# A change to a kernel

A Trainium2 kernel in raw Bass. Each change is traced through the code before it is run; then its result is given, and at the end why.

## The inputs

From the reference program:

~~~python
kernel_name = 'mk_prb_d1_jaxref_r8_b80a78'
~~~

The reference program's inputs, by name, type and shape:

~~~text
L0_attn_x: float32 [2, 2048, 128]
L0_attn_W_spin: float32 [128, 128]
L0_attn_b_spin: float32 [128]
L0_attn_W_global: float32 [128, 128]
L0_attn_W_J: float32 [128, 128]
L0_attn_beta: float32 [1]
L0_ffn_Wg: float32 [16, 128]
L0_ffn_bg: float32 [16]
L0_ffn_Wgu: float32 [16, 128, 256]
L0_ffn_bgu: float32 [16, 256]
L0_ffn_Wd: float32 [16, 128, 128]
L0_ffn_bd: float32 [16, 128]
~~~

## The kernel

This version passes the check below. Parts that the changes do not touch are left out, as marked.

~~~python
from contextlib import ExitStack
import concourse.bass as bass
from concourse import mybir
F32 = mybir.dt.float32
F32R = mybir.dt.float32r
BF16 = mybir.dt.bfloat16
U32 = mybir.dt.uint32
I32 = mybir.dt.int32
ALU = mybir.AluOpType
ACT = mybir.ActivationFunctionType
AX = mybir.AxisListType
P = 128
# ... lines 13 to 15 left out
def build(nc, x, W_spin, b_spin, W_global, W_J, beta, Wg, bg, Wgu, bgu, Wd, bd, out):
    NB, N, D = x.shape
    NE, _, F2 = Wgu.shape
    F = F2 // 2
    assert D == P and F == P and N == 2048 and NB == 2 and NE == 16
    TB = N // P
    NT = NB * TB
    CB = TB // 4
    NCH = NT // 4
    NSB = NCH
    STEPS = NSB * TB
    NSLOT_TILES = 2 * NT + NE
    NG = NSLOT_TILES // 4
    WC = F2 + D
    AC = D + NE
    SCALE = 1.0 / float(D) ** 0.5
    BIG = 3.0e38
    LAG = 2
    RING = 4
    MOE_AT = 5 * TB - 4
# ... lines 36 to 39 left out
    b_d = nc.dram_tensor("b_d", [NE, 2 * D], F32, kind="Internal").ap()
# ... lines 41 to 44 left out
    with ExitStack() as ctx:
# ... lines 46 to 54 left out
        xn = sb("xn", [P, NT, D])
# ... lines 56 to 59 left out
        (late,), (rows1,) = over((("late", [P, 2 * TB * D], F32),), (("rows1", [P, 2, TB, D], F32R),))
        (yr, gy), (rows0,) = over((("yr", [P, 2, 4, 2 * D], F32), ("gy", [P, 2, 4, 2 * D], F32)),
                                  (("rows0", [P, 2, TB, D], F32R),))
        rows = [rows0, rows1]
        gq = sb("gq", [P, 3, 2, 512], F32R)
        sl = sb("sl", [P, NT, AC])
        field, logit = sl[:, :, 0:D], sl[:, :, D:AC]
        (w3_st,), (ph,) = over((("w3_st", [P, 4, P], F32),), (("ph", [P, RING, 512], F32R),))
        (wg_f,), (pl,) = over((("wg_f", [NE, P], F32),), (("pl", [P, RING, 512], F32R),))
        (_, w_f), (w2,) = over((("w_pad", [P, NE, WC], F32), ("w_f", [P, NE, WC], F32)), (("w2", [P, 2, NE, WC], F32R),))
# ... lines 70 to 74 left out
        bd_hl = [b_rows[0:NE, 0], b_rows[0:NE, 1]]
# ... lines 76 to 85 left out
        AE = sb("AE", [P, NB, D + 2])
# ... lines 87 to 89 left out
        stats = sb("stats", [P, NT, 6])
        mv = sb("mv", [P, NT, 2])
        rstd = sb("rstd", [P, NT])
        shift = sb("shift", [P, NT])
        epsc = sb("epsc", [P, 1])
        nhalf = sb("nhalf", [P, 4])
        xsum = sb("xsum", [P, NB, CB + 1])
        mx4 = sb("mx4", [P, 4, 4])
        rden = sb("rden", [P, 4])
        w_slot = sb("w_slot", [P, NG, 4])
        warm = sb("warm", [P, 1])
        iot = sb("iot", [P, NSLOT_TILES], I32)
        mk = sb("mk", [P, 8, NT])
        w12 = sb("w12", [P, 2, NT])
        posu = sb("posu", [P, 2, NT], U32)
        ends = sb("ends", [P, NE])
        tiles_i = sb("tiles_i", [P, NE], I32)
# ... lines 107 to 109 left out
        cols_of = sb("cols_of", [1, NG, 4], I32)
        b_st = th[0:NE, 0:WC]
        ohb = xs[:, 1].rearrange("p a d -> p (a d)").bitcast(BF16)[:, 0:NT * NE]
        mean_bc = wglT
        wgu0 = late[:].rearrange("p (e n) -> p e n", e=NE)
        bufs = [late[:, 512 * k:512 * k + 512] for k in range(8)]
        KEY, OH1, OH2, TOT, INC, RANK = (w.rearrange("p (t e) -> p t e", t=NT) for w in bufs[0:6])
        MASK = bufs[6].rearrange("p (e t) -> p e t", e=NE)
        small = bufs[7][:, 0:5 * NE].rearrange("p (k e) -> p k e", e=NE)
        count_of = small[0:NSLOT_TILES, 2, 0:1]
        rev, j128 = bufs[7][:, 5 * NE:6 * NE], bufs[7][:, 6 * NE:6 * NE + NT]
# ... lines 121 to 124 left out
        PS = ctx.enter_context(nc.psum_tensor("PS", [P, 8, 512], F32))
        S = PS[:, 0:3]
        E = PS[:, 3]
        MX = PS[:, 4:6]
        O = PS[:, 6:8]
        T = MX
        ld_x = [sem(f"ld_x{c}") for c in range(NCH)]
        ld_w, ld_g, ld_o = sem("ld_w"), sem("ld_g"), sem("ld_o")
        ld_b, ld_e, ld_e0 = sem("ld_b"), sem("ld_e"), sem("ld_e0")
        consts, route_consts, zeroed = sem("consts"), sem("route_consts"), sem("zeroed")
# ... lines 135 to 137 left out
        xn_ready = [sem(f"xn_ready{c}") for c in range(NCH)]
# ... lines 139 to 146 left out
        e_fill, e_free = sem("e_fill"), sem("e_free")
        mean_in, mean_ready, o_kept = sem("mean_in"), sem("mean_ready"), sem("o_kept")
        tanh_ready, part_kept = sem("tanh_ready"), sem("part_kept")
        wfold, w_row, w_hi, w_lo = sem("wfold"), sem("w_row"), sem("w_hi"), sem("w_lo")
# ... lines 151 to 153 left out
        dlt, exp_dlt, share = sem("dlt"), sem("exp_dlt"), sem("share")
        oh_ready, routed, eid_ready, route_done = sem("oh_ready"), sem("routed"), sem("eid_ready"), sem("route_done")
        scat = [[sem(f"scat0_{q}") for q in range(4)], [sem("scat1")]]
        weights_in, w_kept, ones_in = sem("weights_in"), sem("w_kept"), sem("ones_in")
        route_dve, route_pool = sem("route_dve"), sem("route_pool")
        xg_in = [sem("xg_in0"), sem("xg_in1")]
        y_out = [sem("y_out0"), sem("y_out1")]
        t_fill, t_hi, t_lo = sem("t_fill"), sem("t_hi"), sem("t_lo")
        gu_done, y_done = sem("gu_done"), sem("y_done")
        gate_ready, up_ready, ga_ready = sem("gate_ready"), sem("up_ready"), sem("ga_ready")
        th_ready, au_ready, y_ready, y_last = sem("th_ready"), sem("au_ready"), sem("y_ready"), sem("y_last")
        gat = [sem(f"gat{k}") for k in range(NSB - 1)]
        gat_last, gat_half = sem("gat_last"), [sem("gat_half0"), sem("gat_half1")]
        x_added, both_added, parts_added, fin_ready = sem("x_added"), sem("both_added"), sem("parts_added"), sem("fin_ready")
        stored = [sem(f"stored{k}") for k in range(NSB)]
# ... lines 169 to 175 stand in the diff
        WEIGHT_LO_AT = {**{28 + n: (n,) for n in range(4)}, **{40 + n: (n,) for n in range(4, 8)},
                        **{60 + n: (8 + 2 * n, 9 + 2 * n) for n in range(4)}}
        def field_at(i):
            k, r = divmod(i - 24, TB)
            return (k, r // 2) if k >= 0 and r in (0, 2) and k != 7 else None
        def query_at(i):
            if i in (4 * TB - 1, 4 * TB + 12):
                return 6 if i == 4 * TB - 1 else None
            return i // TB + 2 if i % TB == 12 and i // TB + 2 < NSB else None
        s_order = [("T", 0), ("T", 1), ("T", 2), ("G", 0), ("T", 3), ("G", 1)]
        e_order = [("S", 0, h) for h in range(8)]
        for i in range(STEPS):
            s_order.append(("X", i))
# ... lines 189 to 192 left out
            for use in SPIN_AT.get(i, ()):
                e_order.append(("S", *use))
            if i in GLOBAL_AT:
                e_order.append(("M", GLOBAL_AT[i]))
            if i in COUNT_AT:
                e_order.append(("R", COUNT_AT[i]))
# ... lines 199 to 202 left out
        e_no = {u: n for n, u in enumerate(e_order)}
        def e_at(use):
            return O[:, 1] if use[0] == "S" and use[2] % 2 else E
        def e_before(use):
            n = e_no[use]
            odd = [use[0] == "S" and use[2] % 2 for use in e_order[:n + 1]]
# ... lines 209 to 215 left out
        def gated_fill(g):
            return g + NG if isinstance(g, int) and g >= NG - 3 else 2 * g + 4
        def bc(ap, shape, at):
            return ap.unsqueeze(at).broadcast_to(shape)
# ... lines 220 to 223 left out
        def _(sp):
            with nc.allow_non_contiguous_dma(reason="small vectors"):
# ... lines 226 to 233 left out
                sp.dma_start(w3_st[0:NE, 3], Wg).then_inc(ld_g, 16)
# ... lines 235 to 239 left out
                for c in range(CB, NCH):
                    load_x(c)
                sp.dma_start(b_st[:, 0:F2], bgu).then_inc(ld_b, 16)
                sp.dma_start(b_st[:, F2:WC], bd).then_inc(ld_b, 16)
                sp.dma_start(w_f[:, :, 0:F2], Wgu.rearrange("e k n -> k e n")).then_inc(ld_e, 16)
                sp.dma_start(wgu0, Wgu[:, 0].partition_broadcast(P)).then_inc(ld_e0, 16)
                sp.dma_start(w_f[:, :, F2:WC], Wd.rearrange("e k n -> k e n")).then_inc(ld_e, 16)
                sp.wait_ge(consts, 10)
                sp.dma_start(
                    slots_x.rearrange("(p r) d -> p (r d)", p=P).rearrange("p (a n) -> p a n", n=4 * D),
                    bc(xs[:, 0].rearrange("p a d -> p (a d)"), [P, NSLOT_TILES // 4, 4 * D], 1)).then_inc(zeroed, 16)
                sp.wait_ge(b_one, 1)
                sp.wait_ge(wfold, 4)
                sp.dma_start(w_f[0:1, :, 0:F2], b_st[:, 0:F2]).then_inc(w_row, 16)
                sp.wait_ge(bd_hi, 1)
                sp.wait_ge(bd_lo, 1)
                sp.dma_start(b_d.rearrange("e (s n) -> e s n", s=2), b_rows[0:NE].bitcast(F32)).then_inc(bd_kept, 16)
# ... lines 257 to 262 left out
                sp.wait_ge(e_fill, e_no["R", 1] + 1)
# ... lines 264 to 272 left out
                def bias_in(g, u):
                    if not (isinstance(g, int) and g < 2):
                        sp.wait_ge(y_done, 2 * g - 2)
# ... lines 276 to 281 left out
                for s in scat[0]:
                    sp.wait_ge(s, 16 * NT // 4)
                sp.wait_ge(scat[1][0], 16 * NT)
                sp.wait_ge(s_fill, s_no["X", CB * TB - 1] + 1)
                for u in range(2):
                    sp.dma_start(xy[:, u], slots_x_v[:, 4 * u:4 * u + 4]).then_inc(xg_in[u], 16)
                def rows_in(g, u):
                    sp.wait_ge(t_fill, rows_fill(g) + 1)
                    sp.dma_start(xy[:, u], slots_x_v[:, bass.ds(4 * g + 8, 4)]).then_inc(xg_in[u], 16)
                def results_out(g, u):
# ... lines 292 to 298 stand in the diff
                for g in range(4):
                    rows_in(g, g % 2)
                with sp.Fori(1, NG // 2 - 2) as j:
                    rows_in(2 * j + 2, 0)
                    results_out(2 * j, 0)
                    bias_in(2 * j, 0)
                    rows_in(2 * j + 3, 1)
                    results_out(2 * j + 1, 1)
                    bias_in(2 * j + 1, 1)
                for g in range(NG - 4, NG + 2):
                    results_out(g, g % 2)
                    if g < NG:
# ... lines 311 to 324 left out
        def _(pool):
# ... lines 326 to 346 left out
            g.iota(pidx[:], [[0, 1]], base=0, channel_multiplier=1).then_inc(route_consts, 1)
            def rows_hi(c):
                g.tensor_copy(rows[c // CB][:, 0, 4 * (c % CB):4 * (c % CB) + 4], xn[:, 4 * c:4 * c + 4]).then_inc(row_h[c // CB], 1)
            def rows_lo(c):
                b, t = c // CB, 4 * (c % CB)
                g.tensor_tensor(rows[b][:, 1, t:t + 4], xn[:, 4 * c:4 * c + 4], rows[b][:, 0, t:t + 4].bitcast(F32),
                                ALU.subtract).then_inc(row_l[b], 1)
# ... lines 354 to 357 left out
            def scales(c):
                n, q = c - CB, slice(4 * c, 4 * c + 4)
                pool.wait_ge(dev_in, c + 1)
                g.tensor_scalar(mv[:, q, 1], mv[:, q, 1], EPS, None, ALU.add).then_inc(var_up, 1)
                g.tensor_scalar(mv[:, q, 0], mv[:, q, 0], -1.0, None, ALU.mult).then_inc(var_up, 1)
                pool.wait_ge(var_up, 2 * n + 2)
                g.tensor_tensor(rstd[:, q], mv[:, q, 1], nhalf[:], ALU.pow).then_inc(root, 1)
                pool.wait_ge(root, n + 1)
                g.tensor_tensor(shift[:, q], mv[:, q, 0], rstd[:, q], ALU.mult).then_inc(scale_ready, 1)
            for c in range(CB):
                pool.wait_ge(xn_ready[c], 1)
            pool.wait_ge(consts, 14)
            rows_of(0)
            rows_of(1)
# ... lines 372 to 378 stand in the diff
                    for t in range(4 * c, 4 * c + 4):
# ... lines 380 to 413 stand in the diff
            pool.wait_ge(s_hi, s_no["T", NCH - 1] + 1)
            for c in range(2):
                if c:
                    pool.wait_ge(eid_ready, 1)
                    pool.wait_ge(bd_kept, 16)
                    pool.indirect_dma_start(b_rows[:].rearrange("t s n -> t (s n)").bitcast(F32), None, b_d,
                                            bass.IndirectOffsetOnAxis(ap=eid_u[0:NSLOT_TILES], axis=0)).then_inc(b_found, 16)
# ... lines 421 to 424 left out
                pool.wait_ge(share, 3)
                for q in range(4):
                    if c:
                        pool.wait_ge(scat[0][q], 16 * NT // 4)
                    part = slice(q * NT // 4, (q + 1) * NT // 4)
# ... lines 430 to 434 left out
            def weights_out(n):
                u = n % 2
                pool.wait_ge(xg_in[u], 16 * (n // 2 + 1))
                g.tensor_copy(w_slot[:, n], xy[:, u, :, 0]).then_inc(w_kept, 1)
# ... lines 439 to 442 left out
            for n in range(NG):
                u = n % 2
                if n + 2 < NG:
# ... lines 446 to 448 left out
                g.tensor_tensor(gu_sb[:, u, 1], gu_sb[:, u, 1], gu_sb[:, u, 0], ALU.mult).then_inc(au_ready, 1)
            pool.wait_ge(y_out[0], 16 * (NG // 2))
            pool.wait_ge(y_out[1], 16 * (NG // 2))
# ... lines 452 to 462 left out
        def _(pe):
# ... lines 464 to 468 left out
            def s_bank(*use):
# ... lines 470 to 472 left out
                return S[:, n % 3]
            def e_bank(*use):
                if e_before(use):
                    pe.wait_ge(e_free, e_before(use))
# ... lines 477 to 490 left out
            turn(O[:, 0, 0:P], spinT[:], ident[:])
            turn(O[:, 0, P:P + NE], wg_f[:], ident[0:NE, 0:NE])
            turn(O[:, 0, 2 * P:3 * P], w3_st[:, 2], ident[:]).then_inc(turned_w, 1)
            mm(O[:, 1, 0:P], w3_st[:, 1], spinT[:], start=True, stop=True).then_inc(bend_fill, 1)
# ... lines 495 to 518 left out
            def idle_products(n):
                for _ in range(n):
                    mm(O[:, 1, P:2 * P], ident[:], ident[:], start=True, stop=True)
# ... lines 522 to 524 left out
            mm(O[:, 1, P:2 * P], spinT[:], bend[:], start=True, stop=True)
            mm(O[:, 1, 2 * P:3 * P], spinT[:], wglT[:], start=True, stop=True).then_inc(h_fill, 1)
# ... lines 527 to 533 left out
            def spins_and_logits(b, h):
                o = e_bank("S", b, h)
                pe.wait_ge(s_lo, s_no["T", CB * b + h // 2] + 1)
                for a in range(2):
                    t = 2 * h + a
                    tok = slice(t * P, (t + 1) * P)
# ... lines 540 to 557 left out
            def score(i):
                k, j = divmod(i, TB)
                b = k // CB
                o = s_bank("X", i)
                if MOE_AT <= i < MOE_AT + 3:
                    pe.wait_ge(up_ready, NG if s_no["X", i] % 3 == 2 else NG - 1)
                if j == 0:
                    pe.wait_ge(cr_done, k + 1)
                    if b and k == CB:
                        pe.wait_ge(s_lo, s_no["T", NCH - 1] + 1)
                three(o, xT[b][:, 0, j * P:(j + 1) * P], xT[b][:, 1, j * P:(j + 1) * P],
                      gq[:, k % 3, 0], gq[:, k % 3, 1]).then_inc(s_fill, 1)
            def values(i):
                k, j = divmod(i, TB)
                b = k // CB
# ... lines 573 to 581 stand in the diff
                    pe.wait_ge(row_l[1], CB)
                    pe.wait_ge(row_c, 1)
                pe.wait_ge(s_lo, s_no["X", i] + 1)
                m = three(O[:, k % 2], rows[b][:, 0, j], rows[b][:, 1, j], ph[:, i % RING], pl[:, i % RING],
                          start=j == 0 or i == MOE_AT, stop=j == TB - 1 or i == MOE_AT - 1)
                m.then_inc(pv_done, 1)
            def global_row(b):
                o = e_bank("M", b)
                pe.wait_ge(mean_ready, b + 1)
# ... lines 591 to 597 stand in the diff
                    pe.wait_ge(cr_done, NSB)
                o = MX[:, 0] if (k, h) == (7, 1) else e_bank("F", k, h)
                b = k // CB
                pe.wait_ge(o_kept, k + 1 + (k == 7 and h))
                pe.wait_ge(e_free, e_no["M", b] + 1)
                for a in range(2):
                    w, q = D + 2, slice((2 * h + a) * P, (2 * h + a + 1) * P)
                    if k == MOE_AT // TB:
                        mm(o[:, a * w:(a + 1) * w], oT_part[:, q], AE[:, b], start=True, stop=False)
                    m = mm(o[:, a * w:(a + 1) * w], oT[:, q], AE[:, b], start=k != MOE_AT // TB, stop=True)
                m.then_inc(e_fill, 1)
            def step(i):
                k, j = divmod(i, TB)
# ... lines 611 to 623 left out
                if i in (MOE_AT - 2, MOE_AT - 1):
                    pe.wait_ge(mx_free, 16 * (MOE_AT // TB + 1) + 15 + i % 2)
# ... lines 626 to 630 left out
                if i in COUNT_AT:
                    count_pairs(COUNT_AT[i])
# ... lines 633 to 638 left out
            def experts_of(g):
                _, columns = nc.values_load_multi_w_load_instructions(
                    cols_of[:, g], engines=(mybir.EngineType.PE,), min_val=0, max_val=(NE - 1) * WC,
                    skip_runtime_bounds_check_because="the chip's own list of experts")
                return columns
            def gate_up(u, columns):
                xh, xl = slotT[u]
                for a, e in enumerate(columns):
                    cols = bass.ds(e, F2)
                    m = three(PS[:, 2 * u + a // 2, (a % 2) * F2:(a % 2 + 1) * F2], xh[:, a], xl[:, a], wh2[:, cols], wl2[:, cols])
# ... lines 649 to 654 left out
            def down(g, u, columns):
                gh, gl = gatedT[u]
                for h in range(2):
                    o = O[:, h].rearrange("p (a s n) -> p a s n", a=2, s=2)
                    if isinstance(g, int) and g == NG - 1:
                        pe.wait_ge(y_last, h + 1)
                    elif not (isinstance(g, int) and g == 0):
                        pe.wait_ge(y_ready, 2 * g + h - 1)
                    cols = [bass.ds(columns[2 * h + a] + F2, D) for a in range(2)]
# ... lines 664 to 670 left out
                    m.then_inc(y_done, 1)
            def b_uses(g, u):
                return 8 * (g - u) + 16
            def expert_step(g, columns, rows=True, results=True):
# ... lines 675 to 680 left out
                if g + 1 < NG:
# ... lines 682 to 691 left out
            pe.wait_ge(w_lo, NE)
            pe.wait_ge(t_lo, rows_fill(0) + 1)
            pe.wait_ge(s_lo, s_no["X", MOE_AT - 1] + 1)
# ... lines 695 to 697 left out
            pe.wait_ge(e_free, e_no["F", 3, 1] + 1)
            columns[1] = experts_of(1)
            expert_step(1, columns, results=False)
            for g in range(2, NG):
                expert_step(g, columns, rows=g + 2 < NG)
            score(MOE_AT)
            pe.wait_ge(t_lo, gated_fill(NG - 2) + 1)
            down(NG - 2, 0, columns[NG - 2])
            turn_gated(NG - 1, 1, 0)
            score(MOE_AT + 1)
            score(MOE_AT + 2)
            pe.wait_ge(t_lo, gated_fill(NG - 1) + 1)
            down(NG - 1, 1, columns[NG - 1])
# ... lines 711 to 718 left out
        def _(act):
            A = nc.scalar.activation
            def deviation(c):
                act.wait_ge(dev_in, c + 1)
                A(rstd[:, 4 * c:4 * c + 4], mv[:, 4 * c:4 * c + 4, 1], ACT.Sqrt, bias=epsc[:]).then_inc(dev_out, 1)
            def normalise(c, first=0, last=4):
# ... lines 725 to 728 left out
                for t in range(4 * c + first, 4 * c + last):
                    ins = A(xn[:, t, 1:D], xn[:, t, 1:D], ACT.Identity, bias=shift[:, t:t + 1], scale=rstd[:, t:t + 1])
                if last == 4:
                    ins.then_inc(xn_ready[c], 1)
            def tokens_hi(c):
                n, b = s_no["T", c], c // CB
                act.wait_ge(s_fill, n + 1)
                A(xT[b][:, 0, 512 * (c % CB):512 * (c % CB) + 512], S[:, n % 3], ACT.Identity,
                  accum_out=xsum[:, b, c % CB:c % CB + 1]).then_inc(s_hi, 1)
            def queries_hi(k):
                n = s_no["G", k]
                act.wait_ge(s_fill, n + 1)
                A(gq[:, k % 3, 0], S[:, n % 3], ACT.Copy).then_inc(s_hi, 1)
            def spins_out(b, h):
                act.wait_ge(e_fill, e_no["S", b, h] + 1)
                t = b * TB + 2 * h
                A(sl[:, t:t + 2], e_at(("S", b, h))[:, 0:2 * AC].rearrange("p (a n) -> p a n", a=2), ACT.Copy).then_inc(e_free, 1)
            act.wait_ge(consts, 3)
            A(warm[:], epsc[:], ACT.Sqrt)
            deviation(0)
            act.wait_ge(turned_w, 1)
            A(wglT[:], O[:, 0, 2 * P:3 * P], ACT.Copy).then_inc(w_out, 1)
            act.wait_ge(bend_fill, 1)
            A(bend[:, 1:P], O[:, 1, 1:P], ACT.Copy, scale=SCALE).then_inc(bend_out, 1)
# ... lines 753 to 756 left out
            A(Hh[:], O[:, 1, P:2 * P], ACT.Copy)
            A(Cg[:], O[:, 1, 2 * P:3 * P], ACT.Copy, scale=1.0 / N).then_inc(h_out, 1)
# ... lines 759 to 761 left out
            A(RGh[:], O[:, 0, 0:AC], ACT.Copy).then_inc(w_out, 1)
# ... lines 763 to 766 left out
            A(brow[:], O[0:1, 0, 0:P], ACT.Copy)
            A(AE[:, 0, 0:D], O[:, 0, 0:D], ACT.Copy)
            A(AE[:, 1, 0:D], O[:, 0, 0:D], ACT.Copy).then_inc(w_out, 1)
            A(warm[:], epsc[:], ACT.Exp)
# ... lines 771 to 783 left out
            def exponent(i):
                n = s_no["X", i]
                act.wait_ge(s_fill, n + 1)
                A(S[:, n % 3], S[:, n % 3], ACT.Exp).then_inc(exp_done, 1)
            def prob_hi(i):
                n = s_no["X", i]
                if i >= RING:
                    act.wait_ge(pv_done, i - RING + 1)
                if MOE_AT <= i < MOE_AT + 2:
                    act.wait_ge(gu_done, NG - 1 + i - MOE_AT)
                if MOE_AT + 2 <= i < MOE_AT + 4:
                    act.wait_ge(y_done, 2 * (NG - 3 + i - MOE_AT))
                act.wait_ge(exp_done, i + 1)
                A(ph[:, i % RING], S[:, n % 3], ACT.Copy).then_inc(s_hi, 1)
            def shift_in(k):
                n = mx_no(k, 16)
                act.wait_ge(mx_fill, n + 1)
                A(gq[0:1, k % 3, 0], MX[0:1, n % 2], ACT.Copy).then_inc(cr_done, 1)
            def values_hi(k):
                act.wait_ge(pv_done, TB * (k + 1))
                A(oT[:], O[:, k % 2], ACT.Copy).then_inc(o_kept, 1)
            def rows_hi(n, bank, g, u):
# ... lines 806 to 808 left out
                A(slotT[u][0], tiles4(T[:, bank]), ACT.Copy).then_inc(t_hi, 1)
            def mean_out(b):
                act.wait_ge(mean_in, b + 1)
                if b:
                    act.wait_ge(e_fill, e_no["M", b - 1] + 1)
                A(mean_bc[:], ident[:], ACT.Identity, bias=xsum[:, b, CB:CB + 1], scale=0.0).then_inc(mean_ready, 1)
            def squash(k):
                act.wait_ge(e_free, e_no["F", k, 1] + 1)
                if k == 0:
                    act.wait_ge(ld_o, 16)
# ... lines 819 to 833 stand in the diff
                    spins_out(*use)
                if j == 2 and k:
                    values_hi(k - 1)
                if j == 12 and k:
                    squash(k - 1)
                if i in (MOE_AT - 2, MOE_AT - 1):
                    act.wait_ge(pv_done, i - 1)
# ... lines 841 to 852 stand in the diff
                    n = WEIGHT_HI_AT[i]
                    if n == 0:
                        act.wait_ge(w_row, 16)
                    A(wh[:, n], w_f[:, n], ACT.Copy).then_inc(w_hi, 1)
                if i in ROW_HI_AT:
                    c = ROW_HI_AT[i]
                    if c == 0:
                        act.wait_ge(route_done, 1)
                    A(rows[1][:, 0, 4 * c:4 * c + 4, 1:D], xn[:, TB + 4 * c:TB + 4 * c + 4, 1:D], ACT.Copy).then_inc(row_h[1], 1)
# ... lines 862 to 865 left out
            A(oT_part[:], O[:, MOE_AT // TB % 2], ACT.Copy).then_inc(part_kept, 1)
            def gated_hi(n, bank, g, u):
                if not (isinstance(g, int) and g < 2):
                    act.wait_ge(y_done, 2 * g - 2)
                act.wait_ge(t_fill, n + 1)
                A(gatedT[u][0], tiles4(T[:, bank]), ACT.Copy).then_inc(t_hi, 1)
            def sigmoid_half(g, u):
# ... lines 873 to 875 left out
                A(th[:], gu_sb[:, u, 0], ACT.Tanh, scale=ALPHA).then_inc(th_ready, 1)
            def y_copy(g, u):
                if g >= 2:
                    act.wait_ge(y_out[u], 16 * (g // 2))
                for h in range(2):
                    act.wait_ge(y_done, 2 * g + h + 1)
                    for a in range(2):
                        ins = A(yr[:, u, 2 * h + a], O[:, h, 2 * D * a:2 * D * a + 2 * D], ACT.Copy,
                                scale=w_slot[:, g, 2 * h + a:2 * h + a + 1])
                    ins.then_inc(y_ready, 1)
            rows_hi(rows_fill(2), 0, 2, 0)
            sigmoid_half(0, 0)
            for n in range(1, NG):
                u = n % 2
                if n + 2 < NG:
                    rows_hi(rows_fill(n + 2), 0, n + 2, u)
                gated_hi(gated_fill(n - 1), 1, n - 1, 1 - u)
                sigmoid_half(n, u)
                if n >= 2:
                    y_copy(n - 2, u)
            exponent(MOE_AT)
            prob_hi(MOE_AT)
# ... lines 898 to 903 stand in the diff
            for h in range(2):
                A(oT[:, 256 * h:256 * h + 256], O[:, 1, 256 * h:256 * h + 256], ACT.Copy).then_inc(o_kept, 1)
            for h in range(2):
                act.wait_ge(e_free, e_no["F", 7, h] + 1)
                f = field[:, NT - 4 + 2 * h:NT - 2 + 2 * h]
                A(f, f, ACT.Tanh, scale=betac[:]).then_inc(tanh_ready, 1)
        @block.vector
        def _(dve):
            v = nc.vector
            count = [0]
            def link(ins):
                count[0] += 1
                ins.then_inc(dchain, 1)
                dve.wait_ge(dchain, count[0])
            def moments(c):
                dve.wait_ge(ld_x[c], 16)
                for t in range(4 * c, 4 * c + 4):
                    ins = v.bn_stats(stats[:, t], xn[:, t])
                link(ins)
                for t in range(4 * c, 4 * c + 4):
                    ins = v.bn_aggr(mv[:, t], stats[:, t])
                ins.then_inc(dev_in, 1)
                v.memset(xn[:, 4 * c:4 * c + 4, 0:1], 1.0)
            def inverse(c):
                dve.wait_ge(dev_out, c + 1)
                r = rstd[:, 4 * c:4 * c + 4]
                link(v.reciprocal(r, r))
                v.scalar_tensor_tensor(out=shift[:, 4 * c:4 * c + 4], in0=mv[:, 4 * c:4 * c + 4, 0], scalar=-1.0, in1=r,
                                       op0=ALU.mult, op1=ALU.mult).then_inc(rstd_ready, 1)
            def normalise(c):
                if c < CB:
                    dve.wait_ge(rstd_ready, c + 1)
                    for t in range(4 * c, 4 * c + 4):
                        ins = v.tensor_scalar(xn[:, t, 1:D], xn[:, t, 1:D], rstd[:, t:t + 1], shift[:, t:t + 1], ALU.mult, ALU.add)
                else:
                    dve.wait_ge(scale_ready, c - CB + 1)
                    for t in range(4 * c, 4 * c + 4):
                        ins = v.scalar_tensor_tensor(out=xn[:, t, 1:D], in0=xn[:, t, 1:D], scalar=rstd[:, t:t + 1],
                                                     in1=shift[:, t:t + 1].broadcast_to([P, D - 1]), op0=ALU.mult, op1=ALU.add)
                ins.then_inc(xn_ready[c], 1)
            def lo(use, dst, high):
                n = s_no[use]
                dve.wait_ge(s_hi, n + 1)
                v.tensor_tensor(dst, S[:, n % 3], high.bitcast(F32), ALU.subtract).then_inc(s_lo, 1)
# ... lines 948 to 952 left out
            def prob_lo(i):
                lo(("X", i), pl[:, i % RING], ph[:, i % RING])
            def maximum(k, q, a, c):
                n = mx_no(k, q)
                dve.wait_ge(mx_fill, n + 1)
                v.tensor_reduce(mx4[:, a, c:c + 1], MX[:, n % 2], AX.X, ALU.max).then_inc(mx_free, 1)
            def shifts(k):
                dve.wait_ge(mx_free, 16 * k + 16)
                v.tensor_reduce(nmz[:, :, 0], mx4[:], AX.X, ALU.max, negate=True).then_inc(nmz_ready, 1)
            def mean_step(b):
                dve.wait_ge(s_hi, s_no["T", CB * b + CB - 1] + 1)
                v.tensor_reduce(xsum[:, b, CB:CB + 1], xsum[:, b, 0:CB], AX.X, ALU.add).then_inc(mean_in, 1)
            def global_in(b):
                dve.wait_ge(e_fill, e_no["M", b] + 1)
                dve.wait_ge(w_cut, 1)
                v.tensor_tensor(AE[0:1, b, 0:D], E[0:1, 0:P], brow[:], ALU.add).then_inc(e_free, 1)
            def combine(k, h):
                w = D + 2
                dve.wait_ge(e_fill, e_no["F", k, h] + 1)
                parts = (MX[:, 0] if (k, h) == (7, 1) else E)[:, 0:2 * w].rearrange("p (a n) -> p a n", a=2)
                link(v.reciprocal(rden[:, 2 * h:2 * h + 2], parts[:, :, D]))
                for a in range(2):
                    t = 4 * k + 2 * h + a
                    ins = v.scalar_tensor_tensor(out=field[:, t], in0=parts[:, a, 0:D], scalar=rden[:, 2 * h + a:2 * h + a + 1],
                                                 in1=field[:, t], op0=ALU.mult, op1=ALU.add)
                ins.then_inc(e_free, 1)
            moments(0)
            dve.wait_ge(ld_w, 48)
            v.tensor_scalar(spinT[:, 1:P], w3_st[:, 0, 1:P], w3_st[:, 0, 0:1], None, ALU.subtract).then_inc(folded, 1)
# ... lines 982 to 984 left out
            v.tensor_scalar(wg_f[:, 1:P], w3_st[0:NE, 3, 1:P], w3_st[0:NE, 3, 0:1], None, ALU.subtract).then_inc(folded, 1)
# ... lines 986 to 992 left out
            v.tensor_tensor(Hl[:], O[:, 1, P:2 * P], Hh[:].bitcast(F32), ALU.subtract).then_inc(h_cut, 1)
# ... lines 994 to 998 left out
            v.tensor_tensor(RGl[:], O[:, 0, 0:AC], RGh[:].bitcast(F32), ALU.subtract).then_inc(w_cut, 1)
# ... lines 1000 to 1013 left out
            moments(6)
            moments(7)
            dve.wait_ge(ld_b, 32)
            up_bias = b_st[:, 0:F2].rearrange("p (f s) -> p f s", s=2)[:, :, 1]
            v.tensor_scalar(up_bias, up_bias, 1.0, None, ALU.add).then_inc(b_one, 1)
            by_expert = "p (e t) -> p e t"
            flat = [P, NE, NT]
# ... lines 1021 to 1053 stand in the diff
                    link(v.tensor_copy(small[:, 1], tiles_i[:]))
                elif piece == 7:
                    link(v.memset(small[:, 2], 1.0))
                    link(v.tensor_tensor_scan(ends[:], small[:, 2], small[:, 1], 0.0, ALU.mult, ALU.add))
                    link(v.tensor_tensor(small[:, 3], ends[:], small[:, 1], ALU.subtract))
# ... lines 1059 to 1072 stand in the diff
                elif piece == 11:
                    link(v.tensor_tensor(small[0:NSLOT_TILES, 3, 0:NE - 1], pidx[0:NSLOT_TILES].broadcast_to([NSLOT_TILES, NE - 1]),
                                         ends[0:NSLOT_TILES, 0:NE - 1], ALU.is_ge))
                elif piece == 12:
                    link(v.tensor_reduce(count_of, small[0:NSLOT_TILES, 3, 0:NE - 1], AX.X, ALU.add))
                    v.tensor_copy(eid_u[0:NSLOT_TILES], count_of)
# ... lines 1079 to 1085 stand in the diff
            def add_x(k):
                dve.wait_ge(ld_x[k], 32)
                dve.wait_ge(tanh_ready, k + 1)
                f = field[:, 4 * k:4 * k + 4]
                v.tensor_tensor(f, f, xs[:, k % 2], ALU.add).then_inc(x_added, 1)
            def add_both(k):
                dve.wait_ge(gat[k], 128)
                v.tensor_tensor(made[:, k % 4], made[:, k % 4], gy[:, k % 2], ALU.add).then_inc(both_added, 1)
            def add_parts(k):
                dve.wait_ge(both_added, k + 1)
                m = made[:, k % 4]
                v.tensor_tensor(m[:, :, 0:D], m[:, :, 0:D], m[:, :, D:2 * D], ALU.add).then_inc(parts_added, 1)
            def finish(k):
# ... lines 1099 to 1101 left out
                v.tensor_tensor(m, m, field[:, 4 * k:4 * k + 4], ALU.add).then_inc(fin_ready, 1)
# ... lines 1103 to 1106 left out
            def step(i):
                k, j = divmod(i, TB)
# ... lines 1109 to 1116 left out
                if k + 1 < NSB:
                    for q in maxima_at(j):
                        maximum(k + 1, q, q // 4, q % 4)
                    if j == 12:
                        shifts(k + 1)
                if field_at(i):
                    combine(*field_at(i))
                if i in (8, 10):
# ... lines 1125 to 1130 stand in the diff
                    c = ROW_LO_AT[i]
                    t = 4 * c
                    dve.wait_ge(row_h[1], c + 1)
                    v.tensor_tensor(rows[1][:, 1, t:t + 4, 1:D], xn[:, TB + t:TB + t + 4, 1:D],
                                    rows[1][:, 0, t:t + 4, 1:D].bitcast(F32), ALU.subtract).then_inc(row_l[1], 1)
                for n in WEIGHT_LO_AT.get(i, ()):
                    dve.wait_ge(w_hi, n + 1)
                    v.tensor_tensor(wl[:, n], w_f[:, n], wh[:, n].bitcast(F32), ALU.subtract).then_inc(w_lo, 1)
# ... lines 1139 to 1146 left out
            v.tensor_copy(bd_hl[0], b_st[:, F2:WC]).then_inc(bd_hi, 1)
            dve.wait_ge(bd_hi, 1)
            v.tensor_tensor(bd_hl[1], b_st[:, F2:WC], bd_hl[0].bitcast(F32), ALU.subtract).then_inc(bd_lo, 1)
# ... lines 1150 to 1153 left out
            def gate_up(g, u):
# ... lines 1155 to 1157 left out
                v.tensor_scalar(gate, t3[:, :, :, 0], LIMIT, 0.5, ALU.min, ALU.mult).then_inc(gate_ready, 1)
                v.tensor_scalar(up, t3[:, :, :, 1], 1.0 - LIMIT, 1.0 + LIMIT, ALU.max, ALU.min).then_inc(up_ready, 1)
            def gated(g, u):
                dve.wait_ge(th_ready, g + 1)
                dve.wait_ge(au_ready, g + 1)
                v.scalar_tensor_tensor(out=gu_sb[:, u, 1], in0=th[:], scalar=1.0, in1=gu_sb[:, u, 1],
                                       op0=ALU.add, op1=ALU.mult).then_inc(ga_ready, 1)
# ... lines 1165 to 1168 left out
                slot_lo(gated_fill(g - 1), 1, gatedT[1 - u])
                gated(g, u)
            gate_up(0, 0)
            slot_lo(rows_fill(2), 0, slotT[0])
            gated(0, 0)
            expert_step(1, 1)
            with dve.Fori(1, NG // 2 - 1) as j:
                expert_step(2 * j, 0)
# ... lines 1177 to 1185 stand in the diff
                                              w_slot[:, g, 2 * h + a:2 * h + a + 1], None, ALU.mult)
                    ins.then_inc(y_last, 1)
            y_copy(NG - 2, 0)
# ... lines 1189 to 1194 stand in the diff
            dve.wait_ge(gat_last, 64)
            for h in range(2):
                dve.wait_ge(gat_half[h], 32)
            dve.wait_ge(ld_x[7], 32)
            m = made[:, 3]
            link(v.tensor_tensor(m, m, gy[:, 1], ALU.add))
            link(v.tensor_tensor(m[:, :, 0:D], m[:, :, 0:D], m[:, :, D:2 * D], ALU.add))
            link(v.tensor_tensor(m[:, :, 0:D], m[:, :, 0:D], xs[:, 1], ALU.add))
            combine(7, 0)
            combine(7, 1)
            for h in range(2):
                t = slice(2 * h, 2 * h + 2)
                dve.wait_ge(tanh_ready, NSB + h)
                v.tensor_tensor(m[:, t, 0:D], m[:, t, 0:D], field[:, NT - 4 + 2 * h:NT - 2 + 2 * h], ALU.add).then_inc(fin_ready, 1)
# ... lines 1209 to 1226 left out
~~~

## The check

Each version is built for the chip and then run in the instruction-level simulator with its race detector on. The run must end, and the outputs must be finite and agree with the reference within bounds. A version can fail by a data race, a semaphore race, a deadlock, NaN or inf, wrong values, a read of memory that it has not written, or a refusal by the build. The simulator fills memory that was never written with NaN and refuses most reads of bytes that still belong to an earlier tile. The race detector takes semaphore waits and drains, with what follows from them, as order. Queue order serves between TensorE's matmuls and transposes, except in the row-tile case below; on another engine it does not order a compute instruction's write after an earlier compute instruction's read, whatever the distance. It also counts as data races, when nothing orders them, two engines on one PSUM bank and 32-partition quadrant, reads included; two matmuls from different row tiles of one tiling mode into one bank and quadrant; and two Pool instructions in which different Q7 cores both read or both write the same 16 partitions, the cores being counted from each operand's start partition. A wait on an engine's compute instruction covers its earlier compute instructions. Most reads of SBUF or PSUM bytes last written under another tensor's name are refused, padding included.

## Change 1, to the kernel above

~~~diff
--- before.py
+++ after.py
@@ -169,7 +169,7 @@
         TURN_AT = {1 + 2 * i: 4 + i for i in range(4)}
         SPIN_AT = {4 + h: [(1, h)] for h in range(8)}
         GLOBAL_AT = {12: 0, 14: 1}
-        COUNT_AT = {19: 0, 21: 1}
+        COUNT_AT = {16: 0, 17: 1}
         ROW_HI_AT = {32 + c: c for c in range(CB)}
         ROW_LO_AT = {44 + c: c for c in range(CB)}
         WEIGHT_HI_AT = {20 + 2 * n: n for n in range(NE)}
@@ -292,7 +292,8 @@
                     if isinstance(g, int) and g == NG:
                         sp.wait_ge(y_last, 2)
                     elif isinstance(g, int) and g == NG + 1:
-                        sp.wait_ge(y_ready, 2 * NG - 2)
+                        sp.wait_ge(y_last, 3)
+                        sp.wait_ge(y_ready, 2 * NG - 3)
                     else:
                         sp.wait_ge(y_ready, 2 * g - 2)
                     sp.dma_start(slots_y_v[:, bass.ds(4 * g - 8, 4)], yr[:, u]).then_inc(y_out[u], 16)
@@ -372,7 +373,15 @@
             scales(4)
             rows_of(2)
             rows_of(3)
-            for c in range(5, NCH):
+            def fold(k):
+                q = slice(k * NE // 4, (k + 1) * NE // 4)
+                g.tensor_tensor(w_f[:, q, 0:F2], w_f[:, q, 0:F2], wgu0[:, q], ALU.subtract).then_inc(wfold, 1)
+            scales(5)
+            pool.wait_ge(ld_e, 32)
+            pool.wait_ge(ld_e0, 16)
+            fold(0)
+            fold(1)
+            for c in range(6, NCH):
                 scales(c)
                 if c >= 6:
                     pool.wait_ge(scale_ready, c - CB + 1)
@@ -380,34 +389,35 @@
                         ins = g.tensor_scalar(xn[:, t, 1:D], xn[:, t, 1:D], rstd[:, t:t + 1], shift[:, t:t + 1], ALU.mult, ALU.add)
                     ins.then_inc(xn_ready[c], 1)
             pool.wait_ge(xn_ready[NCH - 1], 1)
-            pool.wait_ge(ld_e, 32)
-            pool.wait_ge(ld_e0, 16)
-            for k in range(4):
-                q = slice(k * NE // 4, (k + 1) * NE // 4)
-                g.tensor_tensor(w_f[:, q, 0:F2], w_f[:, q, 0:F2], wgu0[:, q], ALU.subtract).then_inc(wfold, 1)
+            fold(2)
+            fold(3)
             pool.wait_ge(wfold, 4)
             g.memset(MASK, 1.0).then_inc(route_consts, 1)
             g.tensor_scalar(rev, iot[:, 0:NE], -1.0, float(NE), ALU.mult, ALU.add).then_inc(route_consts, 1)
             g.tensor_scalar(j128, iot[:, 0:NT], float(P), None, ALU.mult).then_inc(route_consts, 1)
             pool.wait_ge(route_consts, 2)
             g.memset(MASK[:, :, 0:1], 0.0).then_inc(route_consts, 1)
-            full, flat = [P, NT, NE], [P, NE, NT]
-            for c in range(2):
-                pool.wait_ge(route_dve, c + 1)
-                g.tensor_tensor(KEY, KEY, bc(rev, full, 1), ALU.mult).then_inc(route_pool, 1)
-            pool.wait_ge(exp_dlt, 1)
-            g.tensor_scalar(mk[:, 7], mk[:, 5], 1.0, None, ALU.add).then_inc(share, 1)
-            pool.wait_ge(route_dve, 3)
-            g.tensor_tensor(ohb.rearrange("p (t e) -> p t e", t=NT), OH1, OH2, ALU.add).then_inc(oh_ready, 1)
+            flat, half = [P, NE, NT], [P, TB, NE]
+            oh3 = ohb.rearrange("p (t e) -> p t e", t=NT)
+            for b in range(NB):
+                tb = slice(b * TB, b * TB + TB)
+                for c in range(2):
+                    pool.wait_ge(route_dve, 3 * b + c + 1)
+                    g.tensor_tensor(KEY[:, tb], KEY[:, tb], bc(rev, half, 1), ALU.mult).then_inc(route_pool, 1)
+                if b:
+                    pool.wait_ge(exp_dlt, 1)
+                    g.tensor_scalar(mk[:, 7], mk[:, 5], 1.0, None, ALU.add).then_inc(share, 1)
+                pool.wait_ge(route_dve, 3 * b + 3)
+                g.tensor_tensor(oh3[:, tb], OH1[:, tb], OH2[:, tb], ALU.add).then_inc(oh_ready, 1)
             pool.wait_ge(share, 2)
             g.tensor_tensor(w12[:, 1], w12[:, 0], mk[:, 5], ALU.mult).then_inc(share, 1)
             INC_E, TOT_E = (w.rearrange("p (e t) -> p e t", e=NE) for w in (bufs[4], bufs[3]))
-            pool.wait_ge(route_dve, 4)
+            pool.wait_ge(route_dve, 7)
             g.tensor_tensor(INC_E, INC_E, TOT_E, ALU.subtract).then_inc(route_pool, 1)
-            pool.wait_ge(route_dve, 5)
-            pool.wait_ge(route_pool, 3)
+            pool.wait_ge(route_dve, 8)
+            pool.wait_ge(route_pool, 5)
             g.tensor_tensor(INC_E, INC_E, bc(small[:, 4], flat, 2), ALU.add).then_inc(route_pool, 1)
-            pool.wait_ge(route_dve, 6)
+            pool.wait_ge(route_dve, 9)
             g.tensor_tensor(KEY, OH1, RANK, ALU.mult).then_inc(route_pool, 1)
             g.tensor_tensor(TOT, OH2, RANK, ALU.mult).then_inc(route_pool, 1)
             pool.wait_ge(zeroed, 16)
@@ -573,9 +583,9 @@
                 if j == 0 and k >= 2:
                     pe.wait_ge(o_kept, k - 1)
                 if i == MOE_AT:
+                    pe.wait_ge(y_last, 3)
+                if i == 5 * TB:
                     pe.wait_ge(y_ready, 2 * NG - 3)
-                if i == 5 * TB:
-                    pe.wait_ge(y_ready, 2 * NG - 2)
                 if k == 0 and j % 4 == 0:
                     pe.wait_ge(row_l[0], j // 4 + 1)
                 if k == CB and j == 0:
@@ -591,7 +601,7 @@
                 mm(o[:, 0:P], mean_bc[:], Cg[:], start=True, stop=True).then_inc(e_fill, 1)
             def count_pairs(k):
                 o = e_bank("R", k)
-                pe.wait_ge(oh_ready, 1)
+                pe.wait_ge(oh_ready, 2)
                 mm(o, (onesb, tri)[k][:], ohb, start=True, stop=True).then_inc(e_fill, 1)
             def fields(k, h):
                 if (k, h) == (7, 1):
@@ -819,15 +829,13 @@
                 A(field[:, 4 * k:4 * k + 4], field[:, 4 * k:4 * k + 4], ACT.Tanh, scale=betac[:]).then_inc(tanh_ready, 1)
             def step(i):
                 k, j = divmod(i, TB)
-                if not MOE_AT <= i < MOE_AT + 2:
+                if not MOE_AT <= i < MOE_AT + 3:
                     exponent(i)
                     prob_hi(i)
                 if i in TURN_AT:
                     tokens_hi(TURN_AT[i])
                 if query_at(i):
                     queries_hi(query_at(i))
-                if i == MOE_AT + 2:
-                    y_copy(NG - 1, 1)
                 if j == 13 and k + 1 < NSB:
                     shift_in(k + 1)
                 for use in SPIN_AT.get(i, ()):
@@ -841,12 +849,12 @@
                     rows_hi(i % 2, 1 - i % 2, i % 2, i % 2)
                 if i in (9, 13):
                     mean_out(i // 4 - 2)
-                if i == 19:
+                if i == 16:
                     act.wait_ge(e_fill, e_no["R", 0] + 1)
-                    act.wait_ge(route_dve, 3)
+                    act.wait_ge(route_dve, 6)
                     A(bufs[3].rearrange("p (e t) -> p e t", e=NE), E.rearrange("p (t e) -> p e t", t=NT),
                       ACT.Copy).then_inc(e_free, 1)
-                if i == 16:
+                if i == 14:
                     act.wait_ge(dlt, 1)
                     A(mk[:, 5], mk[:, 4], ACT.Exp).then_inc(exp_dlt, 1)
                 if i in WEIGHT_HI_AT:
@@ -898,6 +906,13 @@
             gated_hi(gated_fill(NG - 1), 0, NG - 1, 1)
             exponent(MOE_AT + 1)
             prob_hi(MOE_AT + 1)
+            exponent(MOE_AT + 2)
+            prob_hi(MOE_AT + 2)
+            act.wait_ge(y_out[1], 16 * ((NG - 1) // 2))
+            act.wait_ge(y_done, 2 * NG)
+            for a in range(2):
+                ins = A(yr[:, 1, 2 + a], O[:, 1, 2 * D * a:2 * D * a + 2 * D], ACT.Copy, scale=w_slot[:, NG - 1, 2 + a:3 + a])
+            ins.then_inc(y_ready, 1)
             for i in range(MOE_AT, STEPS):
                 step(i)
             act.wait_ge(pv_done, STEPS)
@@ -1021,33 +1036,38 @@
             TOT_F, INC_F = bufs[3], bufs[4]
             TOT_E, INC_E, KEY_E = (w.rearrange(by_expert, e=NE) for w in (bufs[3], bufs[4], bufs[0]))
             full = [P, NT, NE]
+            half = [P, TB, NE]
+            def choose(b, piece):
+                tb = slice(b * TB, b * TB + TB)
+                lg, key, oh1, oh2 = logit[:, tb], KEY[:, tb], OH1[:, tb], OH2[:, tb]
+                if piece == 0:
+                    dve.wait_ge(e_free, e_no["S", b, 7] + 1)
+                    dve.wait_ge(route_consts, 5)
+                    link(v.tensor_reduce(mk[:, 0, tb], lg, AX.X, ALU.max))
+                    v.tensor_tensor(key, lg, bc(mk[:, 0, tb], half, 2), ALU.is_equal).then_inc(route_dve, 1)
+                elif piece == 1:
+                    dve.wait_ge(route_pool, 2 * b + 1)
+                    link(v.tensor_reduce(mk[:, 1, tb], key, AX.X, ALU.max))
+                    link(v.tensor_tensor(oh1, key, bc(mk[:, 1, tb], half, 2), ALU.is_equal))
+                    link(v.scalar_tensor_tensor(out=lg, in0=oh1, scalar=-BIG, in1=lg, op0=ALU.mult, op1=ALU.add))
+                elif piece == 2:
+                    link(v.tensor_reduce(mk[:, 2, tb], lg, AX.X, ALU.max))
+                    v.tensor_tensor(key, lg, bc(mk[:, 2, tb], half, 2), ALU.is_equal).then_inc(route_dve, 1)
+                    if b:
+                        v.tensor_tensor(mk[:, 4], mk[:, 2], mk[:, 0], ALU.subtract).then_inc(dlt, 1)
+                elif piece == 3:
+                    dve.wait_ge(route_pool, 2 * b + 2)
+                    link(v.tensor_reduce(mk[:, 3, tb], key, AX.X, ALU.max))
+                    v.tensor_tensor(oh2, key, bc(mk[:, 3, tb], half, 2), ALU.is_equal).then_inc(route_dve, 1)
             def route(piece):
-                if piece == 0:
-                    dve.wait_ge(e_free, e_no["S", 1, 7] + 1)
-                    dve.wait_ge(route_consts, 5)
-                    link(v.tensor_reduce(mk[:, 0], logit, AX.X, ALU.max))
-                    v.tensor_tensor(KEY, logit, bc(mk[:, 0], full, 2), ALU.is_equal).then_inc(route_dve, 1)
-                elif piece == 1:
-                    dve.wait_ge(route_pool, 1)
-                    link(v.tensor_reduce(mk[:, 1], KEY, AX.X, ALU.max))
-                    link(v.tensor_tensor(OH1, KEY, bc(mk[:, 1], full, 2), ALU.is_equal))
-                    link(v.scalar_tensor_tensor(out=logit, in0=OH1, scalar=-BIG, in1=logit, op0=ALU.mult, op1=ALU.add))
-                elif piece == 2:
-                    link(v.tensor_reduce(mk[:, 2], logit, AX.X, ALU.max))
-                    v.tensor_tensor(KEY, logit, bc(mk[:, 2], full, 2), ALU.is_equal).then_inc(route_dve, 1)
-                    v.tensor_tensor(mk[:, 4], mk[:, 2], mk[:, 0], ALU.subtract).then_inc(dlt, 1)
-                elif piece == 3:
-                    dve.wait_ge(route_pool, 2)
-                    link(v.tensor_reduce(mk[:, 3], KEY, AX.X, ALU.max))
-                    v.tensor_tensor(OH2, KEY, bc(mk[:, 3], full, 2), ALU.is_equal).then_inc(route_dve, 1)
-                elif piece == 4:
+                if piece == 4:
                     dve.wait_ge(share, 1)
                     v.reciprocal(w12[:, 0], mk[:, 7]).then_inc(share, 1)
                 elif piece == 5:
                     dve.wait_ge(e_free, e_no["R", 0] + 1)
                     link(v.tensor_tensor_scan(INC_F, bufs[6], TOT_F, 0.0, ALU.mult, ALU.add))
                     v.tensor_copy(small[:, 0], INC_E[:, :, NT - 1]).then_inc(route_dve, 1)
-                    dve.wait_ge(route_dve, 4)
+                    dve.wait_ge(route_dve, 7)
                 elif piece == 6:
                     link(v.tensor_scalar(tiles_i[:], small[:, 0], float(P - 1), None, ALU.add))
                     link(v.tensor_scalar(tiles_i[:], tiles_i[:], 7, None, ALU.arith_shift_right))
@@ -1059,14 +1079,14 @@
                     v.tensor_scalar(small[:, 4], small[:, 3], float(P), None, ALU.mult).then_inc(route_dve, 1)
                 elif piece == 8:
                     dve.wait_ge(e_fill, e_no["R", 1] + 1)
-                    dve.wait_ge(route_pool, 4)
+                    dve.wait_ge(route_pool, 6)
                     v.tensor_tensor(RANK, E.rearrange("p (t e) -> p t e", t=NT), INC_E.rearrange("p e t -> p t e"),
                                     ALU.add).then_inc(e_free, 1)
                     dve.wait_ge(e_free, e_no["R", 1] + 1)
                     v.tensor_copy(small[:, 0], small[:, 1]).then_inc(route_dve, 1)
                 elif piece in (9, 10):
                     c = piece - 9
-                    dve.wait_ge(route_pool, 5 + c)
+                    dve.wait_ge(route_pool, 7 + c)
                     link(v.tensor_reduce(mk[:, 6], (KEY, TOT)[c], AX.X, ALU.add))
                     v.tensor_copy(posu[:, c], mk[:, 6]).then_inc(routed, 1)
                     dve.wait_ge(routed, c + 1)
@@ -1079,7 +1099,8 @@
                     v.tensor_scalar(eid[0:NSLOT_TILES], count_of, float(WC), None, ALU.mult).then_inc(eid_ready, 1)
                     dve.wait_ge(eid_ready, 1)
                     v.tensor_copy(small[:, 0], small[:, 1]).then_inc(route_done, 1)
-            ROUTE_AT = {12: 0, 14: 1, 15: 2, 17: 3, 18: 4, 20: 5, 21: 6, 22: 7, 23: 8, 25: 9, 26: 10, 27: 11, 28: 12}
+            CHOOSE_AT = {7: (0, 0), 9: (0, 1), 10: (0, 2), 11: (0, 3), 12: (1, 0), 13: (1, 1), 14: (1, 2), 15: (1, 3)}
+            ROUTE_AT = {16: 4, 17: 5, 18: 6, 19: 7, 20: 8, 22: 9, 23: 10, 24: 11, 25: 12}
             def slot_lo(n, bank, pair):
                 dve.wait_ge(t_hi, n + 1)
                 v.tensor_tensor(pair[1], tiles4(T[:, bank]), pair[0].bitcast(F32), ALU.subtract).then_inc(t_lo, 1)
@@ -1125,6 +1146,8 @@
                     mean_step(i // 2 - 4)
                 if i - 1 in GLOBAL_AT:
                     global_in(GLOBAL_AT[i - 1])
+                if i in CHOOSE_AT:
+                    choose(*CHOOSE_AT[i])
                 if i in ROUTE_AT:
                     route(ROUTE_AT[i])
                 if i in ROW_LO_AT:
@@ -1177,9 +1200,9 @@
                 expert_step(2 * j + 1, 1)
             expert_step(NG - 2, 0, rows=False)
             expert_step(NG - 1, 1, rows=False)
-            def y_copy(g, u):
+            def y_copy(g, u, halves=2):
                 dve.wait_ge(y_out[u], 16 * (g // 2))
-                for h in range(2):
+                for h in range(halves):
                     dve.wait_ge(y_done, 2 * g + h + 1)
                     for a in range(2):
                         ins = v.tensor_scalar(yr[:, u, 2 * h + a], O[:, h, 2 * D * a:2 * D * a + 2 * D],
@@ -1189,6 +1212,7 @@
             prob_lo(MOE_AT)
             slot_lo(gated_fill(NG - 1), 0, gatedT[1])
             prob_lo(MOE_AT + 1)
+            y_copy(NG - 1, 1, halves=1)
             for i in range(MOE_AT, STEPS):
                 step(i)
             prob_lo(STEPS - 1)
~~~

### Trace

1. The hunks in order, with TB=16, NT=32, NCH=8, NG=20, MOE_AT=76.
 - `COUNT_AT` moves from 19/21 to 16/17 (bank E, `e_order`).
 - SP: the last store waits `y_last` 3 and `y_ready` 37.
 - Pool: `fold` is split around `scales(6)` and `scales(7)` (`w_f`, `wgu0`, `wfold`).
 - Pool: KEY and `ohb` are made per batch half, with new `route_dve`/`route_pool` counts.
 - PE: `values` waits are changed (O banks); `oh_ready` goes to 2.
 - ACT: step 78's exponent and `prob_hi` move ahead of the loop. `y_copy(NG-1)` is cut to half 1. The routing copy of bank E and the exponential into `mk[:, 5]` move to steps 16 and 14.
 - DVE: `choose(b, piece)` replaces pieces 0 to 3, with new counts and step tables, and `y_copy(NG-1, 1, halves=1)` is added.

2. `COUNT_AT`. Does `e_no` change? Printed entries near it are M at 12 and 14, then R. `field_at` starts at i=24. The order M0, M1, R0, R1, F is kept, so `e_no` and every count from it are unchanged. M0 has index 16, M1 17, R0 18, R1 19. `e_before`, whose last line is left out, depends on that same list.

3. SP store. `y_ready` comes from ACT: the loop n=2..19 runs `y_copy(0..17)`, giving 36, and the new half gives 37 = 2·20-3. `y_last` gets 2 from `y_copy(NG-2, 0)` and a third from the new DVE half. Each semaphore has one incrementing engine, so no wait can be met by another increment. Both targets are reachable, and together they cover both halves of `yr[:, 1]`.

4. Folds. Could Pool now stop before something SP needs? The loads into `w_f` and `wgu0` follow `load_x(c)` with no printed wait between, so they land without Pool. ACT takes `scale_ready` for chunks 4 and 5, which Pool gives before the folds. `scales(6)` waits `dev_in` 7, from `moments(6)`, which stands before the DVE steps. PE's T6 at step 5 merely waits longer.
 `wgu0` fills all 4096 columns of `late`, which are also KEY, OH1 and the rest. DVE's first KEY write is now at step 7. It waits `route_consts` 5; the fifth increment is `g.memset(MASK[:, :, 0:1], 0.0)`, which Pool issues after `pool.wait_ge(wfold, 4)`. All four folds are therefore finished before KEY is overwritten.

5. Pool and DVE halves, counts by hand.
 - b=0: `choose(0,0)` gives `route_dve` 1; Pool multiplies KEY, `route_pool` 1; `choose(0,1)` waits 1; `choose(0,2)` gives 2; Pool gives 2; `choose(0,3)` waits 2 and gives 3; Pool writes `oh3[:, 0:16]`.
 - b=1: the values are 4, 3, 5, 4, 6. Pool waits 3b+1, 3b+2, 3b+3 = 4, 5, 6, and DVE waits 3 and 4.
 - Afterwards piece 5 gives 7, piece 7 gives 8, piece 8 gives 9, and Pool waits 7, 8, 9. Pool's INC subtract gives 5 and INC add 6, which piece 8 waits; KEY and TOT give 7 and 8, which pieces 9 and 10 wait.
 Every count agrees.

6. Are the half accesses ordered on DVE itself, where the queue alone does not serve? In `choose(b,1)` the reduce, the OH1 compare and the logit update are all linked. The KEY write in `choose(b,2)` therefore follows the OH1 read of KEY. `mk[:, 4]` reads `mk[:, 2]` and `mk[:, 0]` over both halves, and each of the four reductions was linked. The last KEY write, on Pool, waits `route_dve` 9. The shapes hold: `bc(rev, half, 1)` is [P,16,16], and `bc(mk[:, 0, tb], half, 2)` is the same.

7. Logits. `choose(0,0)` waits `e_free` 8. The first eight entries of `e_order` are S,0,h, freed by ACT's `spins_out`. While DVE updates `logit` for t<16, ACT writes `sl[:, t:t+2]` for t≥16, so the bytes are disjoint. `choose(1,0)` waits 16, at step 12. DVE's own first `e_free` increment, for M0, comes at step 13, so it cannot stand in for one of ACT's.

8. Does the tighter schedule deadlock? ACT at step 14 waits `dlt`, which DVE gives in its own step 14. Lines 1109 to 1116 are left out, but the trailing `prob_lo(STEPS - 1)` indicates that a DVE step handles the previous product. ACT also issues exponent(14) and `prob_hi(14)` before that wait, so even the current product would be available. `choose(1,2)` needs no later ACT work, only `choose(1,1)`, which needs Pool's third multiply.
 Pool gives `route_pool` 4 before it waits `exp_dlt`, so `choose(1,3)` is not held by ACT. PE at step 16 waits `oh_ready` 2, which needs DVE step 15 and ACT step 14, both earlier than PE's wait.
 ACT step 16 then needs R0 and `route_dve` 6. DVE step 17 needs ACT's `e_free`, and DVE step 20 needs R1 from PE step 17. No cycle appears.

9. Bank E. R0 writes after M1's free at DVE step 15. ACT copies R0, and R1 goes through `e_bank`, whose lines are partly left out but unchanged. DVE reads R1 at step 20, and the next F comes at 24. `ohb` needs both halves; `oh_ready` 2 comes after both in-order Pool increments. It lies in `xs[:, 1]`. SP's zero fill reads `xs[:, 0]` only, and SP's wait on `e_fill` for R1 is kept. Earlier users of `xs[:, 1]` in left-out lines cannot be judged.

10. `share`: Pool gives 1 after `exp_dlt`, DVE 2 at step 16, Pool 3 after waiting 2. The chain is ordered. `route_done` now comes at step 25, still before `ROW_HI_AT` at 32. Pool's name `full` is gone; no printed Pool line still uses it.

11. ACT's early `prob_hi(78)`. It waits `pv_done` 75 for ring slot 2, which product 74 used. `MOE_AT+2 <= i` gives `y_done` 2·(17+2)=38, so `down(18)` has ended. PE issues `down(18)` and then scores 77 and 78 before `down(19)`, so `s_fill` arrives. Steps 76 and 77 add no S use (`query_at(76)` is None), so `s_hi` stays in `s_order`. The step guard `MOE_AT + 3` skips 78 exactly once.

12. The split of group 19. DVE waits `y_done` 39 and reads O[:, 0]; ACT waits 40 and reads O[:, 1]. The banks differ, as the Trainium skill's PSUM page requires of engines running together. Both wait `y_out[1]` 144, the nine stores of groups 1 to 17, before overwriting `yr[:, 1]`. `down(19)` needs `t_lo` from the earlier `slot_lo` and `y_last` 1 and 2 from `y_copy(18)`, all issued before the new half.
 `w_slot[:, 19]` is written by Pool before `au_ready`. DVE's `gated` waits that, and ACT follows through `ga_ready`, the turn and `t_fill`, though the turn's own wait is in a left-out part.

13. PE reuse of O. `values(76)` has k=4 and writes O[:, 0], after `y_last` 3, DVE's read. `values(80)` has k=5 and writes O[:, 1], after `y_ready` 37, ACT's read. Each wait names the engine that now reads that bank.

14. Weighing. No fault is found in the printed code. The riskiest new access is DVE's KEY write at step 7 over `wgu0`; `dve.wait_ge(route_consts, 5)` behind `pool.wait_ge(wfold, 4)` closes it. The next is the swap of O bank readers, closed by `pe.wait_ge(y_last, 3)`. What remains is the left-out lines around `e_before`, `xs` and DVE's step head. The forecast is a pass.

Verdict before the run: it passes the check (chance of passing: 87 in 100).

### Result

The version passed the check. It also gave the right result on a Trainium2 chip.

## Why change 1 passed

A near version failed with a data race:

~~~text
RaceCondition: Single-core race (core 0)
WRITE(yr) without proper synchronization with prior op READ(yr) that updates y_out1 to 144, but this WRITE only waited on y_out1 >= 128. The prior op is SDMA packets on HWDGE queue of SP (qSPDynamicHW) engines 0,1,2,3,4,5,6,7,8,9,10,11,12,13,14,15 (#86 on engine 0).
Prior Instruction I-212 :  SP DMACopy wait:S[y_ready]>=36 out=[dt.float32@slots_y_set+2228224:[[256, 128], [32768, 4], [1, 256]]] in=[dt.float32@yr_set+1024:[[2048, 128], [256, 4], [1, 256]]] queue=qSPDynamicHW mode=Copy oob_is_err=True cce_op=AluOpType.bypass single_packet=False ant_dge_precooked=True  update:S[y_out1]+=16
[cut]
~~~

From that version to this one:

~~~diff
--- before.py
+++ after.py
@@ -909,4 +909,5 @@
             exponent(MOE_AT + 2)
             prob_hi(MOE_AT + 2)
+            act.wait_ge(y_out[1], 16 * ((NG - 1) // 2))
             act.wait_ge(y_done, 2 * NG)
             for a in range(2):
~~~

The easiest place to break was the reuse of `yr[:, 1]` for group 19. Stores of the odd groups 1 to 17 are nine DMAs, so `y_out[1]` reaches 144 only when group 17's store has finished reading. ACT's loop ends with `y_copy(17, 1)`, whose wait is 16·8 = 128. The earlier kernel got 144 from the wait inside ACT's `y_copy(NG - 1, 1)`. The change removes that call and writes half 1 directly, so it needs its own `act.wait_ge(y_out[1], 16 * ((NG - 1) // 2))`, which is 144.

The near version differs only by lacking that line. Its message names a write of `yr` that waited only for 128, against the store that waits `S[y_ready]>=36` and brings `y_out1` to 144: group 17's store. The writing instruction is cut from the message, but DVE's copy of half 0 waits for 144, and ACT's new half-1 copy has only the 128 of `y_copy(17, 1)` before it, so the write is ACT's. `act.wait_ge(y_done, 2 * NG)` orders it after PE's product, and the printed waits on that path do not include the store. DVE's own 144 wait protects half 0 only.

The deciding rule comes from the code and the message: the overwriting engine needs an order after the DMA's read of the buffer, here by the DMA's full completion count. The Trainium skill's DMA page agrees that only the full increment marks completion.

The trace in hindsight. The forecast was right. Step 12 decided it: it found that both engines wait for 144, nine stores, before overwriting `yr[:, 1]`; ACT's wait is exactly the line the near run lacks. The closing step ranked the KEY write and the O readers first instead, and no printed run tests those as weak points. Steps 8, 9 and 12 leaned partly on left-out lines: the head of DVE's step, `e_bank`, earlier users of `xs[:, 1]`, and the wait of the gated turn. The pass settles these doubts for the checker. The chip run gave the right result as well.

To carry over. When the last use of a double-buffered tile is taken out of its helper or split between two engines, check that each writing engine is still ordered after the latest store's read of that buffer, here by its full completion count; the other engine's wait does not serve unless the writer waits, directly or through other engines, for something which that engine gives after its own wait.
